# A change to a kernel

A Trainium2 kernel in raw Bass. Each change is traced through the code before it is run; then its result is given, and at the end why.

## The inputs

The reference program's inputs, by name, type and shape:

~~~text
L0_attn_a_hidden_states: float32 [8, 1024, 256]
L0_attn_a_mu_x: float32 [256]
L0_attn_a_W_x1: float32 [160, 256]
L0_attn_a_W_x2: float32 [256, 160]
L0_attn_a_x_bias: float32 [5, 256]
L0_attn_a_W_r: float32 [128, 256]
L0_attn_a_W_k: float32 [128, 256]
L0_attn_a_W_v: float32 [256, 256]
L0_attn_a_W_g: float32 [256, 256]
L0_attn_a_A_w: float32 [64, 256]
L0_attn_a_B_w: float32 [128, 64]
L0_attn_a_b_w: float32 [128]
L0_attn_a_bonus: float32 [4, 32]
L0_attn_a_gn_weight: float32 [256]
L0_attn_a_gn_bias: float32 [256]
L0_attn_a_W_o: float32 [256, 256]
L0_attn_b_Wqkv: float32 [256, 768]
L0_attn_b_bqkv: float32 [768]
L0_attn_b_Wout: float32 [256, 256]
L0_attn_b_bout: float32 [256]
L0_ffn_fast_b: float32 [16, 16]
L0_ffn_w_fc: float32 [1024, 256]
L0_ffn_w_proj: float32 [256, 1024]
L0_ffn_u: float32 [1024, 16]
L0_ffn_v: float32 [16, 256]
L0_ffn_gate: float32 []
~~~

## The kernel

This version passes the check below. Parts that the changes do not touch are left out, as marked.

~~~python
import math
from contextlib import ExitStack
import numpy as np
from concourse import mybir
from concourse.bass import AP
F32 = mybir.dt.float32
BF16 = mybir.dt.bfloat16
F32R = mybir.dt.float32r
I32 = mybir.dt.int32
ALU = mybir.AluOpType
ACT = mybir.ActivationFunctionType
AX = mybir.AxisListType
P = 128
BATCH, SEQ, DIM = 8, 1024, 256
KT = DIM // P
TOKENS = BATCH * SEQ
BANK = 512
CHUNK = BANK
# ... lines 19 to 31 left out
HT = HIDDEN // P
HEADS, HD, GROUP = 16, 16, 4
GROUPS = HEADS // GROUP
QB = SEQ // P
HALVES = SEQ // BANK
# ... lines 37 to 39 left out
STACK = SHIFTROW + 2
# ... lines 41 to 45 left out
def constants():
# ... lines 47 to 53 left out
    q, power = np.arange(SEQ), np.asarray([power for _, power in slopes()])[:, None, None]
# ... lines 55 to 63 left out
    c["c_block"] = by_head.reshape(GROUPS, ROWGROUPS, GROUP // ROWGROUPS, 2, P // STACK, STACK, P).transpose(
# ... lines 65 to 67 left out
    by_turn = power.reshape(GROUPS, ROWGROUPS, GROUP // ROWGROUPS, 1, 1, 1) * both_ways
    by_turn = by_turn.transpose(0, 2, 4, 3, 1, 5).reshape(GROUPS, GROUP // ROWGROUPS, P, 2 * ROWGROUPS, P)
# ... lines 70 to 72 left out
    slope = np.asarray([unit * power for unit, power in slopes()]).reshape(GROUPS, 1, ROWGROUPS, GROUP // ROWGROUPS, 1, 1)
    c["c_fall"] = np.exp(slope * two_ways[None, :, None, None]).transpose(0, 1, 4, 3, 2, 5)
    c["c_unit"] = np.tile(np.eye(STACK), (ROWGROUPS, 1))
    c["c_qkscale"] = np.concatenate([np.repeat([HD ** -0.5 / unit for unit, _ in slopes()[:GROUP]], HD),
# ... lines 77 to 79 left out
class Ring:
    def __init__(self, places, free):
        self.places, self.free, self.taken, self.at = places, [free] * len(places), 0, {}
    def take(self, name, used_up):
        i = self.taken % len(self.places)
        self.taken += 1
        self.at[name] = self.places[i]
        before, self.free[i] = self.free[i], used_up
        return self.places[i], before
# ... lines 89 to 105 left out
def recurrent_mixer(nc, banks, x_in, x_out, d):
    with nc.cleanup_on_exit(), ExitStack() as ctx:
# ... lines 108 to 134 left out
        q_up = [[q[i]] + [sb(f"q_up{i}_{l}", [P, CHUNK]) for l in range(1, TREE + 1)] for i in range(2)]
        k_up = [[k[i]] + [sb(f"k_up{i}_{l}", [P, CHUNK]) for l in range(1, TREE + 1)] for i in range(2)]
# ... lines 137 to 148 left out
        rstd, half = sb("rstd", [P, CT * HEADS_A]), sb("half", [P, CT * HEADS_A])
# ... lines 150 to 180 left out
        SCALED = [max(i for i, (j, _) in enumerate(MIXED) if j == mix) + 1 for mix in range(MIXES)]
# ... lines 182 to 197 left out
        def tensor(pe):
            def turn(c, kt):
                b, (used, n) = ring.take(("xt", c, kt), (xt_made, 2 * c + kt + 1))
# ... lines 201 to 206 left out
            def low_rank(c, m):
                b, (used, n) = ring.take(("z", c, m), (z_made, 2 * c + m + 1))
# ... lines 209 to 213 left out
            def mix_in(c, first):
# ... lines 215 to 219 left out
                for i in (first, first + 1):
                    j, kt = MIXED[i]
                    n = ORDER[j]
                    rows = slice((n * LOWRANK + (kt * LOWRANK if n == MIXES - 1 else 0)) % P, None)
                    rows = slice(rows.start, rows.start + LOWRANK)
                    b, (used, value) = ring.take(("mu", c, j, kt), (mu_scaled, 10 * c + i + 1))
# ... lines 226 to 228 left out
            def project(c, w, j, name, used_up, ready, rows=P):
                b, (used, n) = ring.take((name, c), used_up)
# ... lines 231 to 240 left out
            def decays(c):
                b, (used, n) = ring.take(("w", c), (decay_made, 2 * c + 1))
# ... lines 243 to 245 left out
            def values(c, h):
                b, (used, n) = ring.take(("v", c, h), (v_made, 2 * c + h + 1))
# ... lines 248 to 255 left out
            def gates(c, m):
                b, (used, n) = ring.take(("g", c, m), (gated, 2 * c + m + 1))
# ... lines 258 to 261 left out
            def pair_products(c, i):
# ... lines 263 to 270 left out
                for heads in ((0, 2), (1, 3)):
                    for l in range(NEARBY):
                        for at in range(0, P, BLOCK):
                            now = slice(tok + at, tok + at + BLOCK)
                            for h in heads:
                                r = slice(h * HK, (h + 1) * HK)
# ... lines 277 to 280 left out
                    for at in range(0, P, BLOCK):
                        late = tok + BLOCK + at // 2
                        for h in heads:
                            r = slice(h * HK, (h + 1) * HK)
                            last = pe.matmul(products[at:at + BLOCK, h, LEVEL[NEARBY]:], ks[NEARBY][r, tok:tok + BLOCK],
                                             qs[NEARBY][r, late:late + BLOCK // 2], start=True, stop=True, tile_position=(h * HK, at))
                    if heads[0] == 0:
                        last.then_inc(half_multiplied, 1)
                        b, (used, n) = ring.take(("k", c, i), (k_tok_made, t + 1))
# ... lines 290 to 293 left out
            def carry_over(c, i):
                t, keys = CT * c + i, k_tok[(CT * c + i) % 2]
                b, (used, n) = ring.take(("kv", c, i), (state_made, t + 1))
# ... lines 297 to 304 left out
            def output(c, i):
                tok, t = i * P, CT * c + i
                fresh, weights = t % QB == 0, pair[t % 2]
                b, (used, n) = ring.take(("o", c, i), (o_made, t + 1))
# ... lines 309 to 318 left out
            def turn_out(c):
                pe.wait_ge(o_scaled, c + 1)
                for kt in range(KT):
                    b, (used, n) = ring.take(("o_t", c, kt), (o_t_made, 2 * c + kt + 1))
# ... lines 323 to 326 left out
            def project_out(c, i):
                b, (used, n) = ring.take(("y", c, i), (y_added, CT * c + i + 1))
# ... lines 329 to 369 left out
        def scalar(act):
# ... lines 371 to 411 left out
            def take_values(c, h):
                two = slice(2 * h, 2 * h + 2)
# ... lines 414 to 435 left out
            def pair_products(c, i):
# ... lines 437 to 449 left out
                for at in range(0, P, BLOCK):
                    rows = slice(at, at + BLOCK)
# ... lines 452 to 500 left out
        def vector(dve):
# ... lines 502 to 513 left out
            def normalize(c):
                dve.wait_ge(norm_scale, c + 1)
                if c:
                    dve.wait_ge(xn_turned, 2 * c)
                for i in range(CT):
                    dve.tensor_scalar(xn[i][:, :], xs[c % X_BUFS][:, i, :], mean_var[:, i, 0:1], norm_rstd[:, i:i + 1],
                                      ALU.subtract, ALU.mult).then_inc(xn_made, 1)
# ... lines 521 to 630 left out
            for c in TURNS:
# ... lines 632 to 643 left out
                on(c + 2, normalize)
# ... lines 645 to 747 left out
        def sync(sp):
# ... lines 749 to 761 left out
            again = slice((MIXES - 1) * LOWRANK, MIXES * LOWRANK)
# ... lines 763 to 791 left out
def feed_forward(nc, banks, x_in, x_out, d, tag, prepared):
    with nc.cleanup_on_exit(), ExitStack() as ctx:
        sb = lambda n, s, dt=F32: ctx.enter_context(nc.sbuf_tensor(f"{tag}_{n}", s, dt))
        sem = lambda n: nc.alloc_semaphore(f"{tag}_{n}")
# ... lines 796 to 833 left out
        x_hi_made, x_lo_made = sem("x_hi_made"), sem("x_lo_made")
# ... lines 835 to 844 left out
        NORMALIZE, UP, DOWN = 8, HT, 2 * CT
# ... lines 846 to 848 left out
        def steps(n):
            for _ in range(n):
                yield
        def schedule(down, up, normalize):
            for c in range(-2, CHUNKS):
                side_by_side(*([(DOWN, down(c), 1)] if c >= 0 else []),
                             *([(UP, up(c + 1), 1)] if 0 <= c + 1 < CHUNKS else []),
                             *([(NORMALIZE, normalize(c + 2), 1)] if c + 2 < CHUNKS else []))
# ... lines 857 to 859 left out
        def tensor(pe):
            def prepare_weights():
# ... lines 862 to 874 left out
                pe.wait_ge(x_lo_made, KT)
# ... lines 876 to 897 left out
            def normalize(c):
                x_hi, x_lo = x_hi_bufs[c % 2], x_lo_bufs[c % 2]
                yield from steps(3)
                for kt in range(KT):
                    b = normal[(3 * c + kt) % 2]
                    chunk, part = divmod(3 * c + kt - 2, 3)
                    if chunk >= 0 and part == 2:
                        pe.wait_ge(low_made, chunk + 1)
                    elif chunk >= 0:
                        pe.wait_ge(x_lo_made, 2 * chunk + part + 1)
                    for i in range(CT):
                        if kt == 0:
                            pe.wait_ge(xn_made, CT * c + i + 1)
                        last = pe.transpose(b[:, i * P:(i + 1) * P], xn[i][:, kt * P:(kt + 1) * P], ident[:, :])
                    last.then_inc(xn_turned, 1)
                    yield
                if c == 0:
                    prepare_weights()
                yield
                b = normal[(3 * c + 2) % 2]
                pe.wait_ge(x_lo_made, 2 * c + 2)
                passes = [(kt, w, s) for kt in range(KT) for w, s in ((low_by_hi, x_hi), (low_by_lo, x_lo))]
                for n, (kt, w, s) in enumerate(passes):
                    last = pe.matmul(b[0:ROWS, :], w[:, kt, :], s[:, kt, :], start=n == 0, stop=n == len(passes) - 1)
                last.then_inc(low_ready, 1)
                yield from steps(2)
            def up(c):
                x_hi, x_lo, low = x_hi_bufs[c % 2], x_lo_bufs[c % 2], low_bufs[c % 2]
                for m in range(HT):
                    use, cols = HT * c + m, slice(m * P, (m + 1) * P)
# ... lines 928 to 930 left out
                    for kt in range(KT):
                        pe.matmul(b, fc_t[:, kt, cols], x_hi[:, kt, :], start=kt == 0, stop=False)
                        pe.matmul(b, fc_t[:, kt, cols], x_lo[:, kt, :], start=False, stop=False)
                    if m == 0:
                        pe.wait_ge(low_made, c + 1)
                    pe.matmul(b, u3_t[:, cols], low[:, :], start=False, stop=True).then_inc(h_ready, 1)
# ... lines 937 to 955 left out
            schedule(down, up, normalize)
        def scalar(act):
# ... lines 958 to 975 left out
            def normalize(c):
                x_hi, low = x_hi_bufs[c % 2], low_bufs[c % 2]
                yield from steps(3)
                for kt in range(KT):
                    act.wait_ge(xn_turned, 2 * c + kt + 1)
                    if c >= 2:
                        act.wait_ge(h_ready, HT * (c - 1))
                    act.activation(x_hi[:, kt, :], normal[(3 * c + kt) % 2], ACT.Copy).then_inc(x_hi_made, 1)
                    yield
                if c == 0:
                    prepare_weights()
                yield
                act.wait_ge(low_ready, c + 1)
                if c >= 2:
                    act.wait_ge(h_ready, HT * (c - 1))
                act.activation(low[:, :], normal[(3 * c + 2) % 2][0:ROWS, :], ACT.Copy).then_inc(low_hi_made, 1)
                yield from steps(2)
# ... lines 993 to 1004 left out
            def down(c):
                for _ in range(DOWN):
                    yield
            schedule(down, up, normalize)
        def vector(dve):
            def prepare_weights():
# ... lines 1011 to 1013 left out
                def find_scales(w, rows, cols, scale, first_row, base):
                    these = slice(first_row, first_row + rows)
# ... lines 1016 to 1018 left out
                    dve.tensor_scalar(scale[:, 0:rows], scale[:, 0:rows], 1.0 / (cols * P), 1e-5, ALU.mult, ALU.max).then_inc(scales, 1)
# ... lines 1020 to 1023 left out
                def make_ternary(w, rows, cols, first_row, turned):
                    width = cols * P
# ... lines 1026 to 1077 left out
            def normalize(c):
                x, x_hi, x_lo, low = xs[c % X_BUFS], x_hi_bufs[c % 2], x_lo_bufs[c % 2], low_bufs[c % 2]
                if c == 0:
                    take_moments(c)
                yield
                dve.wait_ge(norm_scale, c + 1)
                if c:
                    dve.wait_ge(xn_turned, 2 * c)
                for i in range(CT):
                    dve.tensor_scalar(xn[i][:, :], x[:, i, :], mean_var[:, i, 0:1], norm_rstd[:, i:i + 1],
                                      ALU.subtract, ALU.mult).then_inc(xn_made, 1)
                yield from steps(2)
                for kt in range(KT):
                    dve.wait_ge(x_hi_made, 2 * c + kt + 1)
                    if c >= 2:
                        dve.wait_ge(h_ready, HT * (c - 1))
                    dve.tensor_tensor(x_lo[:, kt, :], normal[(3 * c + kt) % 2], x_hi[:, kt, :].bitcast(F32),
                                      ALU.subtract).then_inc(x_lo_made, 1)
                    yield
                if c == 0:
                    prepare_weights()
                yield
                dve.wait_ge(low_hi_made, c + 1)
                dve.tensor_tensor(low[SUB:2 * SUB, :], normal[(3 * c + 2) % 2][SUB:2 * SUB, :],
                                  low[SUB:2 * SUB, :].bitcast(F32), ALU.subtract).then_inc(low_made, 1)
                yield
                if c + 1 < CHUNKS:
                    take_moments(c + 1)
                yield
# ... lines 1107 to 1127 left out
            schedule(down, up, normalize)
        def gpsimd(pool):
            def prepare_weights():
                for w, rows, cols, first_row, found in ((fc, HT, KT, 0, 3), (proj, KT, HT, HT, 6)):
                    pool.wait_ge(scales, found)
                    for m in range(rows):
# ... lines 1134 to 1136 left out
                        pool.tensor_scalar(below[use % 2][:, 0:cols * P], w[:, m, :], lower[:, use:use + 1], None,
# ... lines 1138 to 1145 left out
            def normalize(c):
                if c == 0:
                    take_rstd(c)
                yield from steps(4)
                if c == 0 and first_use:
                    prepare_weights()
                yield from steps(3)
                if c + 1 < CHUNKS:
                    take_rstd(c + 1)
                yield
            def up(c):
                for _ in range(UP):
# ... lines 1158 to 1173 left out
            schedule(down, up, normalize)
# ... lines 1175 to 1220 left out
def attention(nc, banks, x_in, x_out, d):
    with nc.cleanup_on_exit(), ExitStack() as ctx:
# ... lines 1223 to 1228 left out
        ALL = BATCH * GROUPS
        PAIRS = GROUP // ROWGROUPS
        PARTS = P // STACK
        WIDTH = BANK // 2
        ident, unit = sb("ident", [P, P]), sb("unit", [P, STACK], BF16)
        NEAR = 2 * ROWGROUPS
        NEAR_BLOCKS = 6 * NEAR + 1
# ... lines 1236 to 1241 left out
        b_qk, scale_qk = sb("b_qk", [P, GROUPS]), sb("scale_qk", [P, 1])
        b_scaled = sb("b_scaled", [P, GROUPS])
# ... lines 1244 to 1253 left out
        qk = sb("qk", [P, SEQ])
# ... lines 1255 to 1260 left out
        p_t = [sb(f"p_t{i}", [P, 2, BANK]) for i in range(P_BUFS)]
        pv = sb("pv", [P, BANK])
# ... lines 1263 to 1276 left out
        weights_hi, weights_split = sem("weights_hi"), sem("weights_split")
        bias_ready, bias_made = sem("bias_ready"), sem("bias_made")
        stacked = [sem(f"stacked{i}") for i in range(SETS * GROUP)]
        shift_out, shift_in = sem("shift_out"), [sem(f"shift_in{i}") for i in range(2)]
        stats_made, moments = sem("stats_made"), sem("moments")
        eps_added, norm_scale = sem("eps_added"), sem("norm_scale")
        xn_made, first_xn_made = sem("xn_made"), sem("first_xn_made")
        xn_turned, x_hi_made, x_lo_made = sem("xn_turned"), sem("x_hi_made"), sem("x_lo_made")
        v_ready, v_made = sem("v_ready"), sem("v_made")
        qk_ready, qk_hi_made, qk_made, qk_lo_made = sem("qk_ready"), sem("qk_hi_made"), sem("qk_made"), sem("qk_lo_made")
        near_rows_in = [sem(f"near_rows_in{i}") for i in range(PAIRS)]
        fall_in, p_fallen = [sem(f"fall_in{i}") for i in range(HALVES)], sem("p_fallen")
        row_scores, half_max_made = sem("row_scores"), sem("half_max_made")
        row_max_made, max_turned = sem("row_max_made"), sem("max_turned")
        shift_hi, shift_copied, shift_made = sem("shift_hi"), sem("shift_copied"), sem("shift_made")
        col_scores, p_made, weighed = sem("col_scores"), sem("p_made"), sem("weighed")
        pv_made, pv_turned, recip_made, att_made = sem("pv_made"), sem("pv_turned"), sem("recip_made"), sem("att_made")
        att_turned, att_hi_made, att_lo_made = sem("att_turned"), sem("att_hi_made"), sem("att_lo_made")
        y_ready, y_made, y_added, x_biased = sem("y_ready"), sem("y_made"), sem("y_added"), sem("x_biased")
# ... lines 1296 to 1302 stand in the diff
            def lead():
                for _ in range(STEPS + LEAD):
                    for _ in range(row_parts):
                        next(rows)
                    yield
            for g in range(1 - GROUPS, ALL):
# ... lines 1309 to 1317 stand in the diff
                half, qb, pair = turn // 2 % HALVES, turn // 2 // HALVES % QB, turn // 2 // HALVES // QB
                yield g, turn, pair, qb, half, 1 - turn % 2
        def near_window(pair, qb, rg):
            own, at = int(qb >= CT) * ROWGROUPS + rg, qb % CT
            step = (NEAR if at in (1, 2) else NEAR - own) * (1 if at < 2 else -1)
            block = NEAR + own
            if pair:
                block, step = NEAR_BLOCKS - 1 - block, -step
            table = near_rows[:, block - at * step, :]
            return AP(tensor=table.tensor, offset=table.offset, ap=[table.ap[0], [step * P, CT], [1, P]])
        def falls_of(g):
            return g % GROUPS > 0
        def fallen(t):
            g, at = divmod(t, HALVES * QB)
            before = (g - 1 - (g - 1) // GROUPS) * HALVES * CT if g else 0
            return PAIRS * (before + (min(at, CT) + max(0, at - (HALVES * QB - CT)) if falls_of(g) else 0))
        def fall_loads(g):
            return g // GROUPS * (GROUPS - 1) + g % GROUPS
# ... lines 1336 to 1341 left out
        def tails(weigh, conclude):
# ... lines 1343 to 1349 left out
            def step():
                if waiting and next(waiting[0], waiting) is waiting:
                    waiting.pop(0)
            def follow(t, pair):
                if pair == 0:
                    if (t - 2) % QB == 0:
                        values_of(t - 2, 0)
                        values_of(t - 2, 1)
                        step()
                    else:
                        values_of(t - 2, 1)
                elif (t - 1) % QB:
                    values_of(t - 1, 0)
                    step()
            def finish():
                end = ALL * HALVES * QB
# ... lines 1366 to 1368 left out
                while waiting:
                    step()
# ... lines 1371 to 1378 left out
        def stack_head(queue, g, i):
            first, slot = place(g, i)
            s, rows_q, rows_k = slot_of(g) + i, slice(i * HD, (i + 1) * HD), slice(GW + i * HD, GW + (i + 1) * HD)
            for at, (qpart, kpart) in enumerate(((qk_hi, qk_hi), (qk_hi, qk_lo), (qk_lo, qk_hi))):
                to = slice(first + at * HD, first + (at + 1) * HD)
                queue.dma_start(words(q_stack[to, slot, :]), words(qpart[rows_q, :])).then_inc(stacked[s], 16)
                queue.dma_start(words(k_stack[to, slot, :]), words(kpart[rows_k, :])).then_inc(stacked[s], 16)
        def stack_bias(queue, g, i):
            first, slot = place(g, i)
            queue.dma_start(words(k_stack[first + MAIN:first + SHIFTROW, slot, :]),
                            words(k_bias[g % GROUPS * GROUP + i])).then_inc(stacked[slot_of(g) + i], 16)
        def tensor(pe):
            def add_block_bias(out, g, pair, rg, variant):
                rows = slice(rg * STACK, (rg + 1) * STACK)
                for part in range(PARTS):
                    cols = slice(part * STACK, (part + 1) * STACK)
                    last = pe.matmul(out[:, cols], tables[rows, pair, 1 - variant, part, :], unit[rows, :],
                                     start=False, stop=part == PARTS - 1, tile_position=(rg * STACK, 0))
                return last
            def normalize(b):
                yield
                for i in range(0, QB, 2):
                    yield
                    m, (used, n) = misc.take(("xn", b, i), (x_lo_made, 4 * b + i // 2 + 1))
                    pe.wait_ge(used, n)
                    for j in range(2):
                        if b == 0 and j:
                            pe.wait_ge(first_xn_made, i // 2 + 1)
                        else:
                            pe.wait_ge(xn_made, normalized(b, i + j))
                        for kt in range(KT):
                            at = (kt * 2 + j) * P
                            last = pe.transpose(m[:, at:at + P], xn[j][:, kt * P:(kt + 1) * P], ident[:, :])
                    last.then_inc(xn_turned, 1)
                    yield
# ... lines 1414 to 1418 left out
            def bias_of_values():
                m, (used, n) = misc.take(("bias",), (bias_made, 1))
                pe.wait_ge(used, n)
                pe.wait_ge(out_weights_in, 16 * OUT_WEIGHTS)
                pe.wait_ge(widened, 1)
                pe.matmul(m[:, 0:DIM], b_v_wide[:, 0, :], raw_out[:, 0, :], start=True, stop=False)
                pe.matmul(m[:, 0:DIM], b_v_wide[:, 1, :], raw_out[:, 1, :], start=False, stop=True).then_inc(bias_ready, 1)
            def make_values(b):
                x = x_his[b % 2], x_los[b % 2]
                if b == 0:
                    pe.wait_ge(weights_split, 2)
                pe.wait_ge(x_lo_made, 4 * (b + 1))
                for two in range(VALUES):
                    m, (used, n) = misc.take(("v", b, two), (v_made, VALUES * b + two + 1))
                    pe.wait_ge(used, n)
                    for j in range(2):
                        tokens = slice((2 * two + j) * P, (2 * two + j + 1) * P)
                        last = in_three(m[:, j * DIM:(j + 1) * DIM], lambda part, kt: x[part][:, kt, tokens], lambda part, kt: w_v[part][:, kt, :])
                    last.then_inc(v_ready, 1)
# ... lines 1438 to 1456 stand in the diff
                    yield
            def find_maxima():
                pe.wait_ge(tables_cast, 16 * TABLES)
                for g, turn, pair, qb, half, rg in row_turns():
                    if g < ALL:
                        first, slot = place(g, pair + rg * PAIRS)
                        rows = slice(first, first + SHIFTROW)
                        m, (used, n) = misc.take(("max", g, turn), (half_max_made, STEPS * g + turn + 1))
                        if turn % (STEPS // PAIRS) < ROWGROUPS:
                            pe.wait_ge(stacked[slot_of(g) + pair + rg * PAIRS], 112 * (g // SETS + 1))
                        pe.wait_ge(used, n)
                        pe.matmul(m, q_stack[rows, slot, qb * P:(qb + 1) * P], k_stack[rows, slot, half * BANK:(half + 1) * BANK],
                                  start=True, stop=True, tile_position=(first, 0)).then_inc(row_scores, 1)
                        yield
                    if g and turn == TURN - 1:
                        m, (used, n) = misc.take(("turn", g - 1), (shift_copied, g))
# ... lines 1473 to 1476 left out
                    if g < ALL:
                        yield
            def weigh(t, use, kb, part):
                b, hg = divmod(use // HALVES, GROUPS)
                v, cols = vs[b % 2], slice(part * WIDTH, (part + 1) * WIDTH)
# ... lines 1482 to 1487 left out
                for i in range(GROUP):
                    last = pe.matmul(values[i * SLOT:i * SLOT + VW, cols], v[:, kb, hg * GROUP + i, :],
                                     p_t[(2 * t + i % 2) % P_BUFS][:, i // 2, cols], start=kb == 0 and part == 0, stop=kb == QB - 1 and part == 1,
                                     tile_position=(0, i * SLOT))
                last.then_inc(weighed, 1)
            def conclude(g, half):
                b, hg = divmod(g, GROUPS)
                use = HALVES * g + half
                m, (used, n) = misc.take(("pv", g, half), (att_made, use + 1))
# ... lines 1497 to 1502 left out
                if (hg, half) != (GROUPS - 1, HALVES - 1):
                    return
                pe.wait_ge(att_made, use + 1)
                for n in range(TWOS + 1):
                    tiles = TWOS * b + n
                    if n:
                        m, (used, value) = misc.take(("y", b, n - 1), (y_made, tiles))
                        pe.wait_ge(used, value)
                        pe.wait_ge(att_lo_made, tiles)
                        if tiles == 1:
                            pe.wait_ge(weights_split, 3)
                        for j in range(2):
                            tokens = slice(j * P, (j + 1) * P)
# ... lines 1516 to 1518 left out
                    if n < TWOS:
                        m, (used, value) = misc.take(("att", b, n), (att_lo_made, tiles + 1))
# ... lines 1521 to 1526 left out
            def attend(g, rows):
                b = g // GROUPS
                pe.wait_ge(shift_in[g % 2], 16 * ROWGROUPS * (g // 2 + 1))
                pe.wait_ge(v_made, VALUES * (b + 1))
                for t, half, kb, pair, rg in turns(g):
                    first, slot = place(g, pair + rg * PAIRS)
                    stack, use = slice(first, first + STACK), 2 * t + pair
# ... lines 1534 to 1536 left out
                    last = pe.matmul(out, k_stack[stack, slot, kb * P:(kb + 1) * P], q_stack[stack, slot, half * BANK:(half + 1) * BANK],
# ... lines 1538 to 1550 left out
            schedule(attend, find_maxima, make_stacks, make_values, normalize, row_parts=2)
            finish_tails()
        def scalar(act):
            def normalize(b):
                x_hi = x_his[b % 2]
                yield
                for i in range(0, QB, 2):
                    yield
                    act.wait_ge(xn_turned, 4 * b + i // 2 + 1)
                    if b >= 2:
                        act.wait_ge(qk_ready, 2 * GROUPS * (b - 1))
                        act.wait_ge(v_ready, VALUES * (b - 1))
                    act.activation(x_hi[:, :, i * P:(i + 2) * P], misc.at["xn", b, i].rearrange("p (k n) -> p k n", k=KT),
                                   ACT.Copy).then_inc(x_hi_made, 1)
                    yield
            def make_values(b):
                v = vs[b % 2]
                for two in range(VALUES):
                    act.wait_ge(v_ready, VALUES * b + two + 1)
                    if b >= 2:
                        act.wait_ge(weighed, 2 * HALVES * QB * GROUPS * (b - 1))
# ... lines 1572 to 1583 stand in the diff
                        if g:
                            act.wait_ge(qk_lo_made, use - 1)
                        act.activation(qk[:, cols], misc.at["qk", g, half], ACT.Identity, bias=b_scaled[:, hg:hg + 1],
                                       scale=scale_qk[:, 0:1]).then_inc(qk_made, 1)
                        if use == 1:
                            act.wait_ge(bias_cast, 16)
                            act.wait_ge(qk_hi_made, 2)
                            act.wait_ge(qk_lo_made, 2)
                            for i in range(PAIRS, GROUP):
                                stack_head(act, 0, i)
                    yield
            def find_maxima():
                for g, turn, *_ in row_turns():
                    yield
            def weigh(t, use, kb, part):
                if kb == QB - 1 and part:
# ... lines 1600 to 1603 left out
            def conclude(g, half):
                b, hg = divmod(g, GROUPS)
                yield
                if (hg, half) != (GROUPS - 1, HALVES - 1):
                    return
                for n in range(TWOS + 1):
                    tiles = TWOS * b + n
                    if n:
# ... lines 1612 to 1614 left out
                        act.activation(y[:, :, :], misc.at["y", b, n - 1].rearrange("p (t n) -> p t n", t=2), ACT.Copy).then_inc(y_made, 1)
                    if n < TWOS:
# ... lines 1617 to 1619 left out
                        act.activation(att_hi[:, :, :], misc.at["att", b, n].rearrange("p (k n) -> p k n", k=KT), ACT.Copy).then_inc(att_hi_made, 1)
                    yield
            def attend(g, rows):
                for t, half, kb, pair, rg in turns(g):
                    if rg == ROWGROUPS - 1:
# ... lines 1625 to 1628 left out
                        if use == 0:
                            act.wait_ge(weights_split, 3)
# ... lines 1631 to 1638 left out
            schedule(attend, find_maxima, make_stacks, make_values, normalize)
            finish_tails()
        def vector(dve):
            def split(n, raw, parts):
# ... lines 1643 to 1645 left out
                dve.tensor_tensor(lo[:, :, :], raw[:, :, :], hi[:, :, :].bitcast(F32), ALU.subtract).then_inc(weights_split, 1)
            def normalize(b):
                x = xs[b % X_BUFS]
                dve.wait_ge(x_in_sem[b % X_BUFS], 16 * (b // X_BUFS + 1))
                if b:
                    dve.wait_ge(xn_made, normalized(b - 1, QB - 1))
                for i in range(QB):
                    last = dve.bn_stats(stats[:, i, :], x[:, i, :])
                last.then_inc(stats_made, 1)
                dve.wait_ge(stats_made, b + 1)
                for i in range(QB):
                    last = dve.bn_aggr(mean_var[:, i, :], stats[:, i, :])
                last.then_inc(moments, 1)
                if b == 0:
                    dve.wait_ge(qk_weights_in, 16 * QK_WEIGHTS)
                    dve.tensor_scalar(b_scaled[:, :], b_qk[:, :], scale_qk[:, 0:1], None, ALU.mult).then_inc(scaled, 1)
                    split(0, raw_qk, w_qk)
                yield
                for i in range(0, QB, 2):
                    if b == 0:
                        dve.wait_ge(norm_scale, 1)
                        if i:
                            dve.wait_ge(xn_turned, i // 2)
                        dve.tensor_scalar(xn[1][:, :], x[:, i + 1, :], minus_mean[:, i + 1:i + 2], norm_rstd[:, i + 1:i + 2],
                                          ALU.add, ALU.mult).then_inc(first_xn_made, 1)
                    yield
                    here = slice(i * P, (i + 2) * P)
                    dve.wait_ge(x_hi_made, 4 * b + i // 2 + 1)
                    if b >= 2:
                        dve.wait_ge(qk_ready, 2 * GROUPS * (b - 1))
                        dve.wait_ge(v_ready, VALUES * (b - 1))
                    dve.tensor_tensor(x_los[b % 2][:, :, here], misc.at["xn", b, i].rearrange("p (k n) -> p k n", k=KT),
                                      x_his[b % 2][:, :, here].bitcast(F32), ALU.subtract).then_inc(x_lo_made, 1)
                    yield
            def make_values(b):
                if b == 0:
                    dve.wait_ge(v_weights_in, 16)
                    split(1, raw_v, w_v)
                    dve.wait_ge(out_weights_in, 16 * OUT_WEIGHTS)
                    split(2, raw_out, w_out)
                    dve.tensor_copy(b_v_wide[:, :, :], spread(b_v[:, :], P)).then_inc(widened, 1)
                for i in range(VALUES):
                    if (b, i) == (0, VALUES - 1):
# ... lines 1689 to 1695 stand in the diff
                for g, turn, pair, qb, half, rg in row_turns():
                    if g and turn == 0:
                        dve.wait_ge(half_max_made, STEPS * g)
                        if g >= 2:
                            dve.wait_ge(max_turned, g - 1)
                        both = lambda i: half_max[:, :, i].unsqueeze(1).to_broadcast([P, 2, GROUP * QB])
                        dve.tensor_tensor(row_max[:, :, :], both(0), both(1), ALU.max).then_inc(row_max_made, 1)
                    if g and turn == TURN:
                        dve.wait_ge(max_turned, g)
                        if g >= 2:
                            dve.wait_ge(shift_made, g - 1)
                        dve.tensor_scalar(shift_full[:, :], misc.at["turn", g - 1][0:2 * GROUP * QB, 0:P], -1.0, None, ALU.mult).then_inc(shift_copied, 1)
                    if g < ALL:
                        if g and turn == 0:
                            dve.wait_ge(row_max_made, g)
                        dve.wait_ge(row_scores, STEPS * g + turn + 1)
                        m, largest = misc.at["max", g, turn], half_max[:, (pair + rg * PAIRS) * QB + qb, half:half + 1]
# ... lines 1713 to 1722 left out
            def conclude(g, half):
                b, hg = divmod(g, GROUPS)
                use = HALVES * g + half
                slots = misc.at["pv", g, half].rearrange("p (t h n) -> p t h n", t=CT, h=GROUP)
# ... lines 1727 to 1737 left out
                if (hg, half) != (GROUPS - 1, HALVES - 1):
                    return
                for n in range(TWOS + 1):
                    tiles = TWOS * b + n
                    if n < TWOS:
# ... lines 1743 to 1745 left out
                        dve.tensor_tensor(att_lo[:, :, :], misc.at["att", b, n].rearrange("p (k n) -> p k n", k=KT),
# ... lines 1747 to 1763 left out
            schedule(attend, find_maxima, make_stacks, make_values, normalize)
            finish_tails()
        def gpsimd(pool):
            def load_near_rows(g, pair):
                first = NEAR_BLOCKS - 2 * NEAR if pair else NEAR
                blocks = slice(first, first + NEAR)
                if g:
                    pool.wait_ge(half_max_made, STEPS * (g - 1) + (pair + 1) * STEPS // PAIRS)
                pool.dma_start(near_rows[:, blocks, :], d["c_near_rows"][g % GROUPS, pair]).then_inc(near_rows_in[pair], 16)
            def normalize(b):
                x = xs[b % X_BUFS]
                pool.wait_ge(moments, b + 1)
                if b:
                    pool.wait_ge(xn_made, normalized(b - 1, QB - 1))
                if b == 1:
                    pool.wait_ge(first_xn_made, QB // 2)
                pool.tensor_scalar(norm_rstd[:, :], mean_var[:, :, 1], EPS, None, ALU.add).then_inc(eps_added, 1)
                pool.tensor_scalar(minus_mean[:, :], mean_var[:, :, 0], -1.0, None, ALU.mult)
                pool.wait_ge(eps_added, b + 1)
                pool.tensor_tensor(norm_rstd[:, :], norm_rstd[:, :], minus_half[:, :], ALU.pow).then_inc(norm_scale, 1)
                pool.wait_ge(norm_scale, b + 1)
                yield
                for i in range(0, QB, 2):
                    turned = 4 * b + i // 2
                    if turned:
                        pool.wait_ge(xn_turned, turned)
                    for j in range(2 if b else 1):
                        pool.tensor_scalar(xn[j][:, :], x[:, i + j, :], minus_mean[:, i + j:i + j + 1], norm_rstd[:, i + j:i + j + 1],
                                           ALU.add, ALU.mult).then_inc(xn_made, 1)
                    if b == 1:
                        if i == 0:
                            pool.wait_ge(bias_made, 1)
                        add_bias(0, i)
                        add_bias(0, i + 1)
                    if (b, i) == (0, QB - 2):
                        pool.dma_start(unit[:, :], d["c_unit"]).then_inc(tables_cast, 16)
                        pool.dma_start(tables[:, :, :, :, :], d["c_block"][:, 0:PAIRS]).then_inc(tables_cast, 16)
                        for pair in range(PAIRS):
                            load_near_rows(0, pair)
                    yield
                    yield
            def add_bias(b, i):
                x = xs[b % X_BUFS][:, i, :]
                pool.tensor_tensor(x, x, b_out[:, :], ALU.add).then_inc(x_biased, 1)
            def make_values(b):
                for two in range(VALUES):
                    if b:
# ... lines 1811 to 1821 stand in the diff
                                pool.wait_ge(stacked[slot_of(g - 1) + i], 112 * ((g - 1) // SETS + 1))
                        pool.tensor_copy(qk_hi[:, cols], qk[:, cols]).then_inc(qk_hi_made, 1)
                        pool.wait_ge(qk_hi_made, use + 1)
                        pool.tensor_tensor(qk_lo[:, cols], qk[:, cols], qk_hi[:, cols].bitcast(F32), ALU.subtract).then_inc(qk_lo_made, 1)
                    yield
            def find_maxima():
                lo = slice(0, GROUP * QB)
                for g, turn, *_ in row_turns():
                    if 0 < g < ALL and turn == TURN + 4:
                        load_near_rows(g, PAIRS - 1)
                    if g + 1 < ALL and turn == STEPS // PAIRS + TURN + 4:
                        load_near_rows(g + 1, 0)
                    if g and turn == TURN + 1:
                        pool.wait_ge(shift_copied, g)
                        if g >= 2:
                            pool.wait_ge(shift_out, 16 * (g - 1))
                        pool.tensor_copy(shift[:, :], shift_full[:, :]).then_inc(shift_hi, 1)
# ... lines 1839 to 1843 left out
            def conclude(g, half):
                b, hg = divmod(g, GROUPS)
                yield
                if (hg, half) != (GROUPS - 1, HALVES - 1):
# ... lines 1848 to 1873 left out
            for first in range(0, P, STACK):
                pool.dma_start(q_stack[first + MAIN:first + SHIFTROW, :, :], every_slot(d["c_qrows"])).then_inc(tables_cast, 16)
                pool.dma_start(k_stack[first + SHIFTROW:first + STACK, :, :], every_slot(d["c_krows"])).then_inc(tables_cast, 16)
            pool.wait_ge(half_set, 1)
            schedule(attend, find_maxima, make_stacks, make_values, normalize)
            finish_tails()
        def sync(sp):
            def load(b):
                if b < BATCH:
                    i = b % X_BUFS
                    if b >= X_BUFS:
                        sp.wait_ge(x_out_sem[i], 16 * (b // X_BUFS))
                    sp.dma_start(xs[i][:, :, :], token_tiles(x_in)[:, b * QB:(b + 1) * QB, :]).then_inc(x_in_sem[i], 16)
            def normalize(b):
                for _ in range(NORMALIZE):
                    yield
# ... lines 1890 to 1903 stand in the diff
                for i in IN_TURN:
                    if g or i < PAIRS:
                        stack_head(sp, g, i)
            def find_maxima():
                for after, turn, *_ in row_turns():
                    if after and turn == TURN + 1:
                        g = after - 1
                        slots = slice(g % SETS * PAIRS, (g % SETS + 1) * PAIRS)
                        sp.wait_ge(shift_made, g + 1)
                        if g >= 2:
                            sp.wait_ge(shift_in[g % 2], 16 * ROWGROUPS * (g // 2))
                        sp.dma_start(words(shift_dram[g % 2].rearrange("a h (b n) -> (a h b) n", n=P)), words(shift[:, :])).then_inc(shift_out, 16)
                        sp.wait_ge(shift_out, 16 * (g + 1))
                        for rg in range(ROWGROUPS):
                            rows = slice(rg * STACK + SHIFTROW, (rg + 1) * STACK)
                            sp.dma_start(words(q_stack[rows, slots, :]),
# ... lines 1920 to 1923 left out
            def conclude(g, half):
                b, hg = divmod(g, GROUPS)
                yield
                if (hg, half) != (GROUPS - 1, HALVES - 1):
                    return
                for n in range(TWOS + 1):
                    if b == BATCH - 1 and n:
                        two = slice(2 * n - 2, 2 * n)
# ... lines 1932 to 1934 left out
                if b == BATCH - 1:
# ... lines 1936 to 1939 left out
            def load_fall(g, half):
# ... lines 1941 to 1943 left out
                sp.dma_start(falls[half][:, :, :, :], d["c_fall"][g % GROUPS, half]).then_inc(fall_in[half], 16)
            def attend(g, rows):
                for t, half, kb, pair, rg in turns(g):
# ... lines 1947 to 1951 left out
                    if (half, kb, pair, rg) == (0, QB - 2, 0, 0) and g + 1 < ALL and falls_of(g + 1):
# ... lines 1953 to 1960 left out
            for g in range(GROUPS):
# ... lines 1962 to 1968 left out
            schedule(attend, find_maxima, make_stacks, make_values, normalize)
            finish_tails()
            for i in range(X_BUFS):
                stores = BATCH // X_BUFS + (QB // 2 - 1 if i == (BATCH - 1) % X_BUFS else 0)
# ... lines 1973 to 1979 left out
def build(nc, d, out):
    with ExitStack() as ctx:
        banks = ctx.enter_context(nc.psum_tensor("banks", [P, 8, BANK], F32))
        between = [nc.dram_tensor(f"x{i}", (BATCH, SEQ, DIM), F32, kind="Internal").ap() for i in range(3)]
# ... lines 1984 to 1991 left out
def lay_out(name, a):
    a = np.asarray(a)
    if name in GROUPED:
        qk = a[..., 0:2 * DIM].reshape(a.shape[:-1] + (2, GROUPS, DIM // GROUPS))
        a = np.concatenate([np.swapaxes(qk, -3, -2).reshape(a.shape[:-1] + (2 * DIM,)), a[..., 2 * DIM:]], -1)
# ... lines 1997 to 2001 left out
def kernel(**inputs):
# ... lines 2003 to 2011 left out
    out = nc.dram_tensor("out", (BATCH, SEQ, DIM), F32, kind="ExternalOutput").ap()
    build(nc, d, out)
    return run_bass_kernel_spmd(nc, [arrays], core_ids=[0]).results[0]["out"]
~~~

## The check

Each version is built for the chip and then run in the instruction-level simulator with its race detector on. The run must end, and the outputs must be finite and agree with the reference within bounds. A version can fail by a data race, a semaphore race, a deadlock, NaN or inf, wrong values, a read of memory that it has not written, or a refusal by the build. The simulator fills memory that was never written with NaN and refuses most reads of bytes that still belong to an earlier tile. The race detector takes semaphore waits and drains, with what follows from them, as order. Queue order serves between TensorE's matmuls and transposes, except in the row-tile case below; on another engine it does not order a compute instruction's write after an earlier compute instruction's read, whatever the distance. It also counts as data races, when nothing orders them, two engines on one PSUM bank and 32-partition quadrant, reads included; two matmuls from different row tiles of one tiling mode into one bank and quadrant; and two Pool instructions in which different Q7 cores both read or both write the same 16 partitions, the cores being counted from each operand's start partition. A wait on an engine's compute instruction covers its earlier compute instructions. Most reads of SBUF or PSUM bytes last written under another tensor's name are refused, padding included.

## Change 1, to the kernel above

~~~diff
--- before.py
+++ after.py
@@ -1296,7 +1296,7 @@
         QK_WEIGHTS, OUT_WEIGHTS, TABLES = GROUPS + 2, KT + 2, 2 * ROWGROUPS + 2
         misc = Ring([banks[:, i, :] for i in (5, 6, 7)], (cleared, 1))
         STEPS, STACKS, VALUES, NORMALIZE = GROUP * HALVES * QB, 12, QB // 2, 1 + QB
-        STACK_STEPS = {1: 0, 3: 1}
+        GAPS = (1, 7)
         LEAD, TURN = 16, 4
         def schedule(attend, maxima, stacks, make_values, normalize, row_parts=1):
             rows = maxima()
@@ -1309,9 +1309,10 @@
                 b, last = (g - 1) // GROUPS + 1, g % GROUPS == GROUPS - 1
                 side_by_side(*([(STEPS // ROWGROUPS, attend(g, rows), 1)] if g >= 0 else []),
                              *([(STEPS + LEAD, lead(), 1)] if g == -1 else []),
-                             *([(STACKS, stacks(g + 2), 1)] if 0 <= g + 2 < ALL else []),
+                             *([(STACKS, stacks(g + 2, 0), 1)] if 0 <= g + 2 < ALL else []),
+                             *([(STACKS, stacks(g + 3, 1), 1)] if 0 <= g + 3 < ALL else []),
                              *([(VALUES, make_values(b), 1)] if last and b < BATCH else []),
-                             *([(NORMALIZE, normalize(b), 1)] if g % GROUPS == 1 and b < BATCH else []))
+                             *([(NORMALIZE, normalize(b), 2)] if g % GROUPS == 1 and b < BATCH else []))
         def row_turns():
             for n in range(ALL * STEPS + 2 * TURN):
                 g, turn = divmod(n, STEPS)
@@ -1438,19 +1439,18 @@
                     if (b, two) == (0, VALUES - 1):
                         bias_of_values()
                     yield
-            def make_stacks(g):
+            def make_stacks(g, half):
                 b, hg = divmod(g, GROUPS)
                 x = x_his[b % 2], x_los[b % 2]
                 if g == 0:
                     pe.wait_ge(weights_split, 1)
                 pe.wait_ge(x_lo_made, 4 * (b + 1))
                 for step in range(STACKS):
-                    if step not in STACK_STEPS:
+                    if step != GAPS[half]:
                         yield
                         continue
-                    half = STACK_STEPS[step]
                     cols = slice(half * BANK, (half + 1) * BANK)
-                    m, (used, n) = misc.take(("qk", g, half), (qk_made, 2 * g + half + 1))
+                    m, (used, n) = misc.take(("qk", g, half), (qk_made, 2 * g + 2 - half))
                     pe.wait_ge(used, n)
                     in_three(m, lambda part, kt: w_qk[part][:, kt, hg * 2 * GW:(hg + 1) * 2 * GW],
                              lambda part, kt: x[part][:, kt, cols]).then_inc(qk_ready, 1)
@@ -1572,12 +1572,11 @@
                     act.activation(v[:, 2 * two:2 * two + 2, :, 0:HD], misc.at["v", b, two].rearrange("p (t h n) -> p t h n", t=2, n=HD),
                                    ACT.Copy).then_inc(v_made, 1)
                     yield
-            def make_stacks(g):
+            def make_stacks(g, half):
                 hg = g % GROUPS
                 for step in range(STACKS):
-                    if step in STACK_STEPS:
-                        half = STACK_STEPS[step]
-                        use, cols = 2 * g + half, slice(half * BANK, (half + 1) * BANK)
+                    if step == GAPS[half]:
+                        use, cols = 2 * g + 1 - half, slice(half * BANK, (half + 1) * BANK)
                         act.wait_ge(qk_ready, use + 1)
                         if use == 0:
                             act.wait_ge(scaled, 1)
@@ -1689,7 +1688,7 @@
                         dve.wait_ge(bias_ready, 1)
                         dve.tensor_tensor(b_out[:, :], b_out[:, :], misc.at["bias",][:, 0:DIM], ALU.add).then_inc(bias_made, 1)
                     yield
-            def make_stacks(g):
+            def make_stacks(g, half):
                 for _ in range(STACKS):
                     yield
             def find_maxima():
@@ -1811,11 +1810,10 @@
                         add_bias(b, 2 * two)
                         add_bias(b, 2 * two + 1)
                     yield
-            def make_stacks(g):
+            def make_stacks(g, half):
                 for step in range(STACKS):
-                    if step in STACK_STEPS:
-                        half = STACK_STEPS[step]
-                        use, cols = 2 * g + half, slice(half * BANK, (half + 1) * BANK)
+                    if step == GAPS[half]:
+                        use, cols = 2 * g + 1 - half, slice(half * BANK, (half + 1) * BANK)
                         pool.wait_ge(qk_made, use + 1)
                         if g:
                             for i in range(GROUP):
@@ -1890,14 +1888,16 @@
             def make_values(b):
                 for _ in range(VALUES):
                     yield
-            def make_stacks(g):
+            def make_stacks(g, half):
                 yield
+                if half:
+                    return
                 sp.wait_ge(bias_cast, 16)
                 if g >= SETS:
                     sp.wait_ge(col_scores, STEPS * (g - SETS + 1))
                 for i in IN_TURN:
                     stack_bias(sp, g, i)
-                for _ in range(max(STACK_STEPS) - 1):
+                for _ in range(GAPS[half] - 1):
                     yield
                 sp.wait_ge(qk_hi_made, 2 * (g + 1))
                 sp.wait_ge(qk_lo_made, 2 * (g + 1))
~~~

### Trace

1. Hunks, in order.
 - Constants: `STACK_STEPS = {1: 0, 3: 1}` becomes `GAPS = (1, 7)`.
 - `schedule`: `stacks(g + 2)` splits into `stacks(g + 2, 0)` and `stacks(g + 3, 1)`; the third number of the `normalize` tuple goes from 1 to 2.
 - tensor `make_stacks`: one half per generator, at step `GAPS[half]`; the `misc` release count becomes `2 * g + 2 - half`.
 - scalar `make_stacks`: `use` becomes `2 * g + 1 - half`; it touches `qk`, `qk_made`.
 - vector `make_stacks`: signature only.
 - gpsimd `make_stacks`: the same `use`; it touches `qk_hi`, `qk_lo` and their semaphores.
 - sync `make_stacks`: returns for half 1; half 0 waits `GAPS[half] - 1` further yields.

2. Order of uses. Group G's half 1 is now made in loop g = G-3 at step 7, and its half 0 in loop g = G-2 at step 1. From g = -3: (0, half 1), use 0; then at g = -2 (0, half 0), use 1, and (1, half 1), use 2; at g = -1 (1, half 0), use 3. A middle group 5 gives uses 10 and 11. The last group is ALL-1 = 31: half 1 in loop 28 is use 62, half 0 in loop 29 is use 63. `2 * g + 1 - half` yields exactly these. The release count `2 * g + 2 - half` is use + 1, which is what `qk_made` reaches after that use. The numbering holds.

3. Could `qk[:, cols]` be overwritten before GpSimd has read it? The same half of the previous group is use-2. `act.wait_ge(qk_lo_made, use - 1)` asks for the `qk_lo` subtraction of use-2, and the `qk_hi` copy precedes that on the same engine, so it is covered. For g = 0 the two halves have different columns and nothing came before.

4. Could `qk_hi` of (G+1, half 1) be written while the stack DMAs of group G still read? GpSimd waits `stacked[slot_of(g - 1) + i]` at `112 * ((g - 1) // SETS + 1)`. Six head DMAs and one bias DMA give 7 * 16 = 112, so the full count means all have landed. Group G's half 0 is at step 1 of the same loop, ahead of step 7, so the producer exists. Some of this hunk's context, and the value of `SETS`, are left out.

5. SyncE: the first yield, then for half 0 `range(0)`, so the waits on `qk_hi_made` and `qk_lo_made` at `2 * (g + 1)` come at step 1. After use 2g+1, which is half 0 of g, both counts are 2g+2. Half 1 returns after one yield and issues nothing. The ScalarE heads of group 0 are issued at `use == 1`, now half 0, after waits for 2 and 2; both halves are then made. These close on the counts.

6. Where is the `x_hi`/`x_lo` input of half 1? Batch b's activations come from `normalize(b)`, scheduled when `g % GROUPS == 1` with `b = (g - 1) // GROUPS + 1`: g = -3 gives b = 0, g = 1 gives b = 1, g = 5 gives b = 2. Before the change, batch 0's first stack was `stacks(0)` at g = -2, a whole loop later. Now `stacks(0, 1)` runs in loop g = -3, side by side with `normalize(0)`. Likewise `stacks(4, 1)`, batch 1, runs in loop g = 1 beside `normalize(1)`. This is presumably why `normalize` was given the 2.

7. What does TensorE emit, and when? In its `make_stacks` the line `pe.wait_ge(x_lo_made, 4 * (b + 1))` stands ahead of `for step in range(STACKS)`. A generator runs up to its first yield on its first `next`, so this wait is emitted at step 0, not at step 7 where the matmuls are. For g = 0 it is preceded by `pe.wait_ge(weights_split, 1)`, which VectorE meets in the first step of its `normalize(0)`.

8. What supplies `x_lo_made >= 4`? VectorE increments it once per token pair, four times per batch, each after `x_hi_made >= i // 2 + 1`. ScalarE raises `x_hi_made` after `xn_turned >= i // 2 + 1`. TensorE raises `xn_turned` in its own `normalize(0)`: one `next` reaches the opening yield, then each pair takes two, with the transposes in the 3rd, 5th, 7th and 9th `next`. All nine steps must therefore be emitted on TensorE ahead of the wait.

9. Can the interleaving put nine `normalize` steps before stack step 0? `side_by_side` is among the lines left out. Its tuples carry a step count, a generator and a number, and the stack steps number 12 against `NORMALIZE = 1 + QB` = 9. If the 2 doubles the pace, `normalize` ends about half way through the loop, near step 6 of 12, which fits a half-1 matmul at step 7 but not a wait at step 0. Read as two steps per turn, it still gives only a couple of steps before the first stack step. Only a rule that drains `normalize` first would save it. At most the opening yields, perhaps one pair, precede the wait.

10. Following it: TensorE's stream stands at `x_lo_made >= 4` with at least the later transposes of `normalize(0)` behind it. The Trainium skill's page on the PSUM buffer allows nothing but LDWEIGHTS to be pulled forward past in-flight matmuls, and the transposes are matmuls issued after a blocking wait. ScalarE waits for `xn_turned`, VectorE for `x_hi_made`, GpSimd for `xn_turned` before refilling `xn`. No other line increments these. The cycle is closed and no engine moves.

11. Do the other engines share this fault? ScalarE's and GpSimd's `make_stacks` wait only inside the step-7 branch, and VectorE's waits for nothing, so only TensorE's preamble is too early. The `x_hi` reuse wait `qk_ready >= 2 * GROUPS * (b - 1)` for b = 2 asks for 8, that is uses 0 to 7, groups 0 to 3, all made by loop 1; it closes.

12. Weighing. The counts, buffers and stack DMAs stay consistent under the new order. The first and decisive fault is TensorE's early wait for activations whose transposes it has yet to issue, met in loop g = -3 and independent of timing. The only uncertainty is the unseen interleaver. The forecast is a deadlock.

Verdict before the run: it deadlocks (chance of passing: 10 in 100).

### Result

The version deadlocked.

~~~text
DeadlockException: Deadlock detected!
simulate(): machine quiescent with 13 timeline(s) still parked — deadlock:
  Core 0: PE waits for DVE, DVE waits for ACT, ACT waits for PE.
  Core 0: PE is stuck at I-17645 (EventSemaphore, just before kernel.py:1412): b_x_lo_made (Sem141) is 0 and must be >= 4. DVE I-37877 (TensorTensor, kernel.py:1676) would add 1, but DVE is stuck at it; 31 more instructions would add to it.
  Core 0: DVE is stuck at I-37877 (TensorTensor, kernel.py:1676): b_x_hi_made (Sem140) is 0 and must be >= 1. ACT I-33988 (Activation, kernel.py:1563) would add 1, but ACT is stuck at it; 31 more instructions would add to it.
  Core 0: ACT is stuck at I-33988 (Ac
~~~

## Trying a fix

Steps 7 to 10 found this fault. PE is stuck at `x_lo_made` 0, needing 4, just before the transpose line 1412; DVE needs `x_hi_made` 1, and ACT, whose line is cut, waits for PE. The wait has to follow `normalize(0)`, so it belongs in the `GAPS[half]` step.

~~~diff
--- before.py
+++ after.py
@@ -1445,9 +1445,9 @@
                 if g == 0:
                     pe.wait_ge(weights_split, 1)
-                pe.wait_ge(x_lo_made, 4 * (b + 1))
                 for step in range(STACKS):
                     if step != GAPS[half]:
                         yield
                         continue
+                    pe.wait_ge(x_lo_made, 4 * (b + 1))
                     cols = slice(half * BANK, (half + 1) * BANK)
                     m, (used, n) = misc.take(("qk", g, half), (qk_made, 2 * g + 2 - half))
~~~

TensorE now waits at step 7 for half 1, directly before the matmuls that read `x_hi` and `x_lo`. If the 2 doubles the pace of `normalize`, its nine steps are emitted near step 6 of 12, and the cycle opens. The reads stay guarded. The unseen `side_by_side` could still put the last transposes later, and the left-out value of `SETS` decides whether GpSimd's wait on `stacked` closes in the same loop. Three sets would suffice, so a pass is likely. Chance of passing: 85 in 100.

The patched version passed the check.

The run confirms that the transposes of `normalize(0)` now precede TensorE's wait; the patched version was not run on a chip. The patch cures the fault, adds no order and gives up no part of the change. `weights_split` still stands at step 0, harmless because VectorE meets it without TensorE. The wait could also stand directly before `in_three`. The forecast's pace of `normalize` and its three sets were guesses at left-out lines.

## Why change 1 failed

The rule that decides comes from the code: a generator's lines before its first `yield` enter the engine's stream at step 0, and a blocking wait holds everything issued later on that engine. Before the change `stacks(0)` ran at g = -2, a loop after `normalize(0)`, so an early wait did no harm. A chip would hang too (not run): the Trainium skill's PSUM page has matmuls start in program order, and these waits form a cycle whatever the timing.

The trace in hindsight. The forecast of a deadlock was right. Step 7 decided it, and steps 8 and 10 closed the cycle; all three hold. Step 9 rested on a guess about `side_by_side`, which is left out. The message puts the wait ahead of even the first pair's transposes, at the low end of that step's "At most the opening yields, perhaps one pair". Step 4 left `SETS` open; the patched version passed with the same numbering and raises no objection to steps 2 to 5.

To carry over. When a generator-based schedule moves a stage into the same loop as its producer, check what each engine's generator emits before its first `yield`: a wait there is issued at step 0, and it deadlocks where the same engine must still issue, after it, work that the wait depends on.
